# A change to a kernel

A Trainium2 kernel in Tile for eight cores. Each change is traced through the code before it is run; then its result is given, and at the end why.

## The inputs

From the reference program:

~~~python
kernel_name = 'mk_early_fusion_d1_tok_img768_r4_e32d27'
~~~

The reference program's inputs, by name, type and shape, before any split over the cores:

~~~text
x: bfloat16 [16, 3, 96, 96]
txt: bfloat16 [16, 32, 192]
L0_tok_W: bfloat16 [192, 768]
L0_tok_bias: bfloat16 [192]
L0_attn_qkv_w: bfloat16 [576, 192]
L0_attn_qkv_b: bfloat16 [576]
L0_attn_proj_w: bfloat16 [192, 192]
L0_attn_proj_b: bfloat16 [192]
L0_ffn_Wg: bfloat16 [192, 4]
L0_ffn_bg: bfloat16 [4]
L0_ffn_We: bfloat16 [4, 192, 8]
L0_ffn_be: bfloat16 [4, 8]
L0_ffn_W1: bfloat16 [4, 8, 192, 768]
L0_ffn_b1: bfloat16 [4, 8, 768]
L0_ffn_W2: bfloat16 [4, 8, 768, 192]
L0_ffn_b2: bfloat16 [4, 8, 192]
~~~

## The kernel

This version passes the check below.

~~~python
import contextlib
import concourse.bass as bass
from concourse import mybir
from concourse.masks import make_identity
from concourse.kernels.custom_comms.mesh import tile_mesh_allgather_device, tile_mesh_alltoall_device
BF = mybir.dt.bfloat16
F32 = mybir.dt.float32
ACT = mybir.ActivationFunctionType
ALU = mybir.AluOpType
AX = mybir.AxisListType
ALL = ("core_a", "core_b", "hbm")
GRP = [list(range(8))]
N = 68
def input_shard_spec():
    return {
        "x": (ALL, None, None, None),
        "txt": (ALL, None, None),
        "L0_ffn_We": (("core_a", "core_b"), None, None),
        "L0_ffn_be": (("core_a", "core_b"), None),
        "L0_ffn_W1": (("core_a", "core_b"), "hbm", None, None),
        "L0_ffn_b1": (("core_a", "core_b"), "hbm", None),
        "L0_ffn_W2": (("core_a", "core_b"), "hbm", None, None),
        "L0_ffn_b2": (("core_a", "core_b"), "hbm", None),
    }
def kernel(tc, ins, outs):
    nc = tc.nc
    ins = {k: v[tuple(slice(None) for _ in v.shape)] for k, v in ins.items()}
    out = outs[0][:, :, :]
    with tc.tile_pool(name="c", bufs=1) as cp, contextlib.ExitStack() as stack:
        ppl = stack.enter_context(tc.tile_pool(name="psl", bufs=1, space=bass.MemoryType.PSUM))
        with tc.tile_pool(name="ps", bufs=1, space=bass.MemoryType.PSUM) as pp:
            env = _body(nc, tc, ins, out, cp, pp, ppl, stack)
        with tc.tile_pool(name="ps2", bufs=1, space=bass.MemoryType.PSUM) as pp2:
            _experts(dict(env, pp2=pp2))
def _body(nc, tc, ins, out, cp, pp, ppl, stack):
    turn = [0, 0, None]
    def sm(shape, dt):
        k = turn[2]
        if k is None:
            k = turn[0]
            turn[0] ^= 1
        return (ppl if k else pp).tile(shape, dt, name="sm", tag=f"sm{k}", bufs=2)
    def big(shape, k=0):
        return pp.tile(shape, F32, name="big", tag=f"big{k}", bufs=1)
    x_sb = cp.tile([128, 2, 6, 96], BF, name="x_sb")
    tokw = cp.tile([96, 1792], BF, name="tokw")
    txb = cp.tile([96, 192], BF, name="txb")
    qw_in = cp.tile([96, 6, 192], BF, name="qw_in")
    wqkv = cp.tile([97, 2, 36, 32], BF, name="wqkv")
    pw_in = cp.tile([96, 2, 192], BF, name="pw_in")
    pwp = cp.tile([96, 2, 12, 32], BF, name="pwp")
    ident = cp.tile([128, 128], BF, name="ident")
    make_identity(nc, ident[:])
    nc.vector.memset(x_sb[:], 0.0)
    nc.vector.memset(txb[64:96], 0.0)
    nc.vector.memset(tokw[:, 1536:1792], 0.0)
    nc.sync.dma_start(out=tokw[:, 0:1536].rearrange("p (t k) -> p t k", t=2),
                      in_=ins["L0_tok_W"].rearrange("(t p) k -> p t k", p=96))
    for b in range(2):
        for c in range(3):
            for s in range(2):
                eng = nc.gpsimd if c == 2 else (nc.sync, nc.scalar)[s]
                dma = eng.dma_start(out=x_sb[64 * s + 16 * c:64 * s + 16 * c + 16, b, :, 0:96 - 8 * s],
                              in_=ins["x"][b, c].rearrange("(ph pi) w -> pi ph w", pi=16)[:, :, 8 * s:96])
                if eng is nc.sync:
                    x_dma = dma
        if b == 0:
            nc.scalar.dma_start(out=txb[0:64], in_=ins["txt"].rearrange("b n c -> (b n) c"))
    nc.vector.memset(wqkv[:], 0.0)
    nc.vector.memset(wqkv[96:97, 1, 12:25, 16:17], 1.0)
    nc.vector.memset(pwp[:], 0.0)
    nc.sync.dma_start(out=qw_in[:], in_=ins["L0_attn_qkv_w"].rearrange("(t p) c -> p t c", p=96))
    with tc.issue_after(x_dma.ins), nc.allow_non_contiguous_dma(reason="small biases"):
        nc.sync.dma_start(out=txb[64:65, :], in_=ins["L0_tok_bias"].unsqueeze(0))
        nc.sync.dma_start(out=wqkv[96:97, 1, :, 0:16], in_=ins["L0_attn_qkv_b"].rearrange("(o h d) -> o h d", o=1, d=16))
        nc.sync.dma_start(out=pw_in[:], in_=ins["L0_attn_proj_w"].rearrange("(t p) c -> p t c", p=96))
        last_dma = nc.sync.dma_start(out=pwp[:, :, 0, 16:17], in_=ins["L0_attn_proj_b"].rearrange("(t p o) -> p t o", p=96, o=1))
    nc.scalar.preload_act_table_set("natural_log_exp_and_others")
    sel = cp.tile([96, 2, N], BF, name="sel")
    nc.gpsimd.memset(sel[:], 0.0)
    for b in range(2):
        nc.gpsimd.affine_select(out=sel[32 * b:32 * b + 32, b], in_=sel[32 * b:32 * b + 32, b], compare_op=ALU.not_equal,
                                fill=1.0, base=36, pattern=[[-1, N]], channel_multiplier=1)
    sela = cp.tile([72, 2, N], BF, name="sela")
    nc.gpsimd.memset(sela[:], 0.0)
    for b in range(2):
        nc.gpsimd.tensor_copy(out=sela[:, b, 0:36], in_=ident[0:72, 36 * b:36 * b + 36])
    selb = cp.tile([96, 72], BF, name="selb")
    nc.vector.memset(selb[:], 0.0)
    nc.vector.memset(selb[64:65], 1.0)
    ones = cp.tile([128, 128], BF, name="ones")
    nc.vector.memset(ones[:], 1.0)
    bones = cp.tile([128, 4, 32], BF, name="bones")
    nc.vector.memset(bones[:], 0.0)
    for j in range(4):
        nc.vector.memset(bones[32 * j:32 * j + 32, j, :], 1.0)
    wpp = cp.tile([128, 3, 12, 32], BF, name="wpp")
    nc.vector.memset(wpp[:], 0.0)
    nident = cp.tile([N, N], BF, name="nident")
    nc.vector.tensor_scalar(out=nident[:], in0=ident[0:N, 0:N], scalar1=-1.0, scalar2=None, op0=ALU.mult)
    mxp, xms = [], []
    for b in range(2):
        t = cp.tile([N, 3, 4, 32], BF, name=f"mxp{b}")
        nc.vector.memset(t[:], 0.0)
        mxp.append(t)
        t = cp.tile([128, 2, 64], BF, name=f"xm_{b}")
        xms.append(t)
    xl = cp.tile([128, 2, 2, 4], BF, name="xl")
    w1 = cp.tile([128, 4, 2, 768], BF, name="w1")
    w2 = cp.tile([128, 4, 6, 192], BF, name="w2")
    b1t = cp.tile([128, 4, 6], BF, name="b1t")
    b2t = cp.tile([128, 4, 192], BF, name="b2t")
    b1r = cp.tile([128, 4, 768], BF, name="b1r")
    nc.gpsimd.memset(b1r[:], 0.0)
    one1 = cp.tile([128, 64], BF, name="one1")
    nc.gpsimd.memset(one1[:], 0.0)
    for p in (0, 64):
        nc.gpsimd.memset(one1[p:p + 1], 1.0)
    wr = cp.tile([128, 2, 13], BF, name="wr")
    nc.gpsimd.memset(wr[0:64, 1], 0.0)
    br = cp.tile([128, 13], BF, name="br")
    Wg, We, bg, be = ins["L0_ffn_Wg"], ins["L0_ffn_We"][0], ins["L0_ffn_bg"], ins["L0_ffn_be"][0]
    with tc.issue_after(last_dma.ins), nc.allow_non_contiguous_dma(reason="small router weights"):
        for e in range(0, 4, 2):
            nc.sync.dma_start(out=w1[:, e:e + 2, 0], in_=ins["L0_ffn_W1"][0, e:e + 2, 0:128].rearrange("e p m -> p e m"))
            for p in (0, 64):
                nc.sync.dma_start(out=w1[p:p + 64, e:e + 2, 1], in_=ins["L0_ffn_W1"][0, e:e + 2, 128:192].rearrange("e p m -> p e m"))
            nc.sync.dma_start(out=w2[:, e:e + 2], in_=ins["L0_ffn_W2"][0, e:e + 2].rearrange("e (p j) d -> p e j d", p=128))
        nc.sync.dma_start(out=b1t[:], in_=ins["L0_ffn_b1"][0].rearrange("e (p j) -> p e j", p=128))
        for p in (0, 64):
            nc.sync.dma_start(out=b1r[p:p + 1], in_=ins["L0_ffn_b1"][0:1])
        pid = nc.sync.partition_id()
        half = pid % 2
        other = (pid + 1) % 2
        g_own = pid // 2
        for k, p in ((0, 0), (1, 64)):
            r = slice(128 * k, 128 * k + 128 - p)
            nc.sync.dma_start(out=wr[p:128, k, 0:4], in_=Wg[r])
            nc.sync.dma_start(out=wr[p:128, k, 4:8], in_=We[r, bass.ds(half * 4, 4)])
            nc.sync.dma_start(out=wr[p:128, k, 8:12], in_=We[r, bass.ds(other * 4, 4)])
            nc.sync.dma_start(out=wr[p:128, k, 12:13], in_=Wg[r, bass.ds(g_own, 1)])
        nc.sync.dma_start(out=br[:, 0:4], in_=bg.unsqueeze(0).to_broadcast([128, 4]))
        nc.sync.dma_start(out=br[:, 4:8], in_=be[bass.ds(half * 4, 4)].unsqueeze(0).to_broadcast([128, 4]))
        nc.sync.dma_start(out=br[:, 8:12], in_=be[bass.ds(other * 4, 4)].unsqueeze(0).to_broadcast([128, 4]))
        nc.sync.dma_start(out=br[:, 12:13], in_=bg[bass.ds(g_own, 1)].unsqueeze(0).to_broadcast([128, 1]))
        nc.sync.dma_start(out=b2t[:].rearrange("p e d -> p (e d)"),
                          in_=ins["L0_ffn_b2"][0].rearrange("e d -> (e d)").unsqueeze(0).to_broadcast([128, 768]))
    b1f = cp.tile([128, 4, 6], F32, name="b1f")
    nc.gpsimd.tensor_copy(out=b1f[:], in_=b1t[:])
    eps5 = cp.tile([128, 1], F32, name="eps5")
    nc.vector.memset(eps5[:], 1e-5)
    tiny = cp.tile([128, 1], F32, name="tiny")
    nc.vector.memset(tiny[:], 1e-30)
    nhalf = cp.tile([128, 1], F32, name="nhalf")
    nc.vector.memset(nhalf[:], -0.5)
    wtok = cp.tile([128, 8, 192], BF, name="wtok")
    for hf in range(2):
        ps = sm([128, 4, 192], BF)
        for q in range(4):
            pj = hf * 4 + q
            for t in range(2):
                for s in range(2):
                    o = 768 * t + 8 * s + pj
                    nc.tensor.transpose(out=ps[64 * s:64 * s + 64, q, 96 * t:96 * t + 96],
                                        in_=tokw[:, o:o + 1009:16], identity=ident[0:96, 0:96])
        if hf == 0:
            nc.vector.tensor_copy(out=wtok[:, 0:4], in_=ps[:])
        else:
            nc.scalar.copy(out=wtok[:, 4:8], in_=ps[:])
    for k in range(2):
        ps = sm([96, 6, 96], BF)
        for t in range(6):
            nc.tensor.transpose(out=ps[:, t], in_=qw_in[:, t, 96 * k:96 * k + 96], identity=ident[0:96, 0:96])
        dst = wqkv[0:96, k, :, 0:16]
        src = ps[:].rearrange("p t (h d) -> p (t h) d", d=16)
        if k == 0:
            nc.vector.tensor_copy(out=dst, in_=src)
        else:
            nc.scalar.copy(out=dst, in_=src)
    def proj_prep():
        nc.gpsimd.tensor_copy(out=pwp[:, :, :, 0:16], in_=pw_in[:].rearrange("p t (h d) -> p t h d", d=16))
        ps = sm([128, 3, 2, 96], BF)
        for g in range(3):
            for t in range(2):
                nc.tensor.transpose(out=ps[:, g, t], in_=pwp[:, t, 4 * g:4 * g + 4].rearrange("p h d -> p (h d)"),
                                    identity=ident[0:96, 0:96])
        nc.scalar.copy(out=wpp[:, :, :, 0:16], in_=ps[:].rearrange("p g t (h d) -> p g (t h) d", d=16))
    cnt_u = [0]
    last_exp = [None]
    def ut(shape, dt, name):
        cnt_u[0] += 1
        return cp.tile(shape, dt, name=f"{name}_u{cnt_u[0]}")
    def layernorm(h, n, pool, diag):
        st6 = ut([n, 6], F32, name="st6")
        nc.vector.bn_stats(out=st6[:], in_=h)
        st = ut([n, 2], F32, name="st2")
        nc.vector.bn_aggr(out=st[:], in_=st6[:])
        r = ut([n, 1], F32, name="rs_r")
        t = ut([n, 1], F32, name="rs_t")
        if pool:
            nc.vector.tensor_scalar(out=t[:], in0=st[:, 1:2], scalar1=1e-5, scalar2=None, op0=ALU.add)
            nc.gpsimd.tensor_tensor(out=r[:], in0=t[:], in1=nhalf[0:n], op=ALU.pow)
        else:
            nc.scalar.activation(t[:], st[:, 1:2], ACT.Ln, bias=eps5[0:n])
            nc.scalar.activation(r[:], t[:], ACT.Exp, scale=-0.5)
        hc = ut([n, 192], BF, name="hc")
        if not diag:
            nc.vector.tensor_scalar(out=hc[:], in0=h, scalar1=st[:, 0:1], scalar2=r[:], op0=ALU.subtract, op1=ALU.mult)
            return hc
        def centre():
            nc.vector.tensor_scalar(out=hc[:], in0=h, scalar1=st[:, 0:1], scalar2=None, op0=ALU.subtract)
        def scale():
            dg = ut([n, n], BF, name="dg")
            nc.vector.tensor_scalar(out=dg[:], in0=ident[0:n, 0:n], scalar1=r[:], scalar2=None, op0=ALU.mult)
            return dg
        return hc, centre, scale
    xT = ut([97, 2, 2, N], BF, name="xT")
    nc.gpsimd.memset(xT[96:97, 1], 1.0)
    def normalised(h, n, lo, hi, pool):
        hc, centre, diag = layernorm(h, n, pool, True)
        centre()
        dg = diag()
        ps = sm([96, 2, n], F32)
        for k in range(2):
            nc.tensor.matmul(ps[:, k], hc[:, 96 * k:96 * k + 96], dg[:], start=True, stop=True)
        nc.vector.tensor_copy(out=xT[0:96, :, :, lo:hi], in_=ps[:].rearrange("p k (b n) -> p k b n", b=2))
    turn[2] = 1
    normalised(txb[0:64], 64, 36, 68, True)
    turn[2] = 0
    x_pj = x_sb[:].rearrange("p b ph (pw k) -> p (b ph pw) k", k=16)
    hp = sm([72, 192], F32)
    for pj in range(8):
        nc.tensor.matmul(hp[:], x_pj[:, :, pj], wtok[:, pj, :], start=(pj == 0), stop=False)
    nc.tensor.matmul(hp[:], selb[:], txb[:], start=False, stop=True)
    normalised(hp[:], 72, 0, 36, False)
    h_hi = ut([72, 192], BF, name="h_hi")
    h_lo = ut([72, 192], BF, name="h_lo")
    nc.scalar.copy(out=h_hi[:], in_=hp[:])
    nc.vector.tensor_tensor(out=h_lo[:], in0=hp[:], in1=h_hi[:], op=ALU.subtract)
    qkb = ut([128, 2, 3, 2, N], BF, name="qk")
    for b in range(2):
        turn[2] = b
        for z in range(2):
            ps = sm([128, 3, N], F32)
            for g in range(3):
                for k in range(2):
                    nc.tensor.matmul(ps[:, g], wqkv[0:96 + k, k, 12 * z + 4 * g:12 * z + 4 * g + 4].rearrange("p h d -> p (h d)"),
                                     xT[0:96 + k, k, b], start=(k == 0), stop=(k == 1))
            (nc.vector.tensor_copy, nc.scalar.copy)[z](out=qkb[:, z, :, b], in_=ps[:])
    Xs = [cp.tile([128, 2, 8, 64], BF, name=f"X_{b}") for b in range(2)]
    XLt = cp.tile([128, 2, 16, 8], BF, name="XL")
    nc.gpsimd.memset(XLt[:], 0.0)
    XL = XLt[:, :, 8:16]
    rec = [cp.tile([64, 8, 192], BF, name=f"rec{b}") for b in range(2)]
    recl_t = cp.tile([64, 8, 192], BF, name="recl")
    nc.gpsimd.memset(recl_t[:], 0.0)
    recl = recl_t[0:8]
    allo = [cp.tile([n, 8, 192], BF, name=f"allo{n}_{b}") for b, n in enumerate((64, 64, 8))]
    shared = [t[:] for t in (*Xs, *rec)] + [XL, recl] + [t[:] for t in allo]
    cc = stack.enter_context(tc.collective(replica_groups=GRP, shared_outs=shared, sems=len(shared) + 2))
    sems = list(cc.sems)
    def send(dst, src, **pattern):
        s = sems.pop(0)
        inc = cc.remote_dma_broadcast_einops(dst, src, remote_sem=s, **pattern)
        cc.wait_inc(s, inc, acquire=[dst])
    h1s = []
    SYNC = mybir.DependencyInfo(mybir.DependencyClass.Sync, mybir.DependencyReason.DATA)
    def image(b):
        qb, kb = qkb[:, 0, :, b], qkb[:, 1, :, b]
        def scores(lh, rh, jj, rows=16):
            t = big([128, 2, 512], jj)
            for j2 in range(2):
                j = jj * 2 + j2
                for g in range(3):
                    nc.tensor.matmul(t[0:N, j2, g * N:(g + 1) * N], lh[32 * j:32 * j + rows, g, :],
                                     rh[32 * j:32 * j + rows, g, :], start=True, stop=True)
            return t[0:N, :, 0:3 * N].rearrange("p j (g m) -> p j g m", m=N)
        def attend(E, o_ps):
            for j in range(4):
                nc.tensor.matmul(o_ps[32 * j:32 * j + 32, 1, :], ones[0:N, 0:32],
                                 E[:, j, :, :].rearrange("p g n -> p (g n)"), start=True, stop=True)
            for j in range(4):
                for g in range(3):
                    h = g * 4 + j
                    nc.tensor.matmul(o_ps[32 * j:32 * j + 32, 0, g * N:(g + 1) * N], v[:, h, :], E[:, j, g, :],
                                     start=True, stop=True)
            lz = ut([128, 3 * N], F32, name="lz")
            nc.scalar.activation(lz[:], o_ps[:, 1], ACT.Ln)
            return o_ps, lz
        def factors(o_ps, lz):
            rz = ut([128, 3 * N], F32, name="rz")
            nc.scalar.activation(rz[:], lz[:], ACT.Exp, scale=-1.0)
            return o_ps, rz
        def attend_q(E):
            o_ps = sm([128, 420], F32)
            zq = o_ps[0:N, 408:420]
            def sums(js):
                for j in js:
                    for g in range(3):
                        h = g * 4 + j
                        nc.tensor.matmul(zq[:, h:h + 1], E[:, j, g, :], ones[0:N, 0:1], start=True, stop=True)
            def products(js):
                for j in js:
                    for g in range(3):
                        h = g * 4 + j
                        nc.tensor.matmul(o_ps[32 * j:32 * j + 32, g * N:(g + 1) * N], v[:, h, :], E[:, j, g, :],
                                         start=True, stop=True)
            sums((0, 1))
            products((0, 1))
            sums((2, 3))
            products((2, 3))
            rzq = ut([N, 12], BF, name="rzq")
            with nc.allow_low_precision("softmax factors in bf16"):
                nc.vector.reciprocal(out=rzq[:], in_=zq)
            oc = ut([128, 3 * N], F32, name="oc")
            nc.scalar.copy(out=oc[:], in_=o_ps[:, 0:204])
            return o_ps, oc, rzq
        def spread(o_ps, oc, rzq):
            rzb = o_ps[:, 204:408]
            for j in range(4):
                for g in range(3):
                    h = g * 4 + j
                    nc.tensor.matmul(rzb[32 * j:32 * j + 32, g * N:(g + 1) * N], rzq[:, h:h + 1].to_broadcast([N, 32]),
                                     nident[:], start=True, stop=True)
            return oc, rzb
        def scaled_q(oc, rzb):
            o = ut([128, 3, N], BF, name="oT")
            nc.vector.scalar_tensor_tensor(out=o[:].rearrange("p g n -> p (g n)"), in0=rzb, scalar=-1.0, in1=oc[:],
                                           op0=ALU.mult, op1=ALU.mult)
            return o
        def scaled(o_ps, rz):
            o = ut([128, 3, N], BF, name="oT")
            nc.vector.tensor_tensor(out=o[:].rearrange("p g n -> p (g n)"), in0=o_ps[:, 0], in1=rz[:], op=ALU.mult)
            return o
        for jj in range(2):
            S = scores(qb, kb, jj)
            nc.vector.tensor_reduce(out=mxp[b][:, :, 2 * jj:2 * jj + 2, 16].rearrange("p g j -> p j g"), in_=S,
                                    op=ALU.max, axis=AX.X)
            yield
        v = ut([N, 12, 32], BF, name="v")
        def values():
            v_ps = sm([N, 384], F32)
            for k in range(2):
                nc.tensor.matmul(v_ps[:], xT[0:96 + k, k, b], wqkv[0:96 + k, k, 24:36].rearrange("p h d -> p (h d)"),
                                 start=(k == 0), stop=(k == 1))
            nc.scalar.copy(out=v[:].rearrange("p h d -> p (h d)"), in_=v_ps[:])
        if b == 0:
            values()
            yield
        mt = sm([128, 3, N], F32)
        for g in range(3):
            nc.tensor.matmul(mt[:, g], mxp[b][:, g].rearrange("p j d -> p (j d)"), nident[:], start=True, stop=True)
        q2 = ut([128, 3, N], BF, name="q2")
        nc.vector.tensor_tensor(out=q2[:], in0=mt[:], in1=qb, op=ALU.add)
        yield
        if b == 1:
            values()
            yield
        E1 = ut([N, 4, 3, N], BF, name="E1")
        for jj in range(2):
            ST = scores(kb, q2, jj, 17)
            nc.scalar.activation(E1[:, 2 * jj:2 * jj + 2], ST, ACT.Exp, scale=0.25)
            yield
        o1 = attend(E1, sm([128, 2, 3 * N], F32))
        if b == 1:
            yield
        o1 = factors(*o1)
        if b == 0:
            proj_prep()
        yield
        oT = scaled(*o1)
        yield
        pj_ps = sm([128, 3, N], F32)
        for go in range(3):
            for g in range(3):
                nc.tensor.matmul(pj_ps[:, go], wpp[:, g, 4 * go:4 * go + 4].rearrange("p h d -> p (h d)"), oT[:, g],
                                 start=(g == 0), stop=(g == 2))
        pjf = pj_ps[:].rearrange("p g n -> p (g n)")
        sq = ut([128, 3 * N], BF, name="sq")
        nc.scalar.activation(sq[:], pjf, ACT.Square)
        yield
        ss = sm([128, 3 * N], F32)
        nc.tensor.matmul(ss[:], bones[:].rearrange("p j d -> p (j d)"), sq[:], start=True, stop=True)
        ln2 = ut([128, 3 * N], F32, name="ln2")
        nc.scalar.activation(ln2[:], ss[:], ACT.Ln, bias=tiny[:])
        rn = ut([128, 3 * N], F32, name="rn")
        nc.scalar.activation(rn[:], ln2[:], ACT.Exp, scale=-0.5)
        yield
        sT = ut([128, 3, N], BF, name="sT")
        nc.vector.scalar_tensor_tensor(out=sT[:].rearrange("p g n -> p (g n)"), in0=rn[:], scalar=1e12, in1=pjf,
                                       op0=ALU.min, op1=ALU.mult)
        yield
        E2 = ut([N, 4, 3, N], BF, name="E2")
        mx2 = ut([N, 4, 3], BF, name="mx2")
        S2s = [scores(sT, sT, jj) for jj in range(2)]
        X2s = [ut([N, 2, 3, N], BF, name="X2") for _ in range(2)]
        def again(jj):
            Ds = []
            for j in (2 * jj, 2 * jj + 1):
                D = sm([128, 3, N], F32)
                for g in range(3):
                    m = nc.tensor.matmul(D[0:N, g], sT[32 * j:32 * j + 16, g], sT[32 * j:32 * j + 16, g],
                                         start=(g == 0), stop=False)
                Ds.append(D)
            fence = nc.sync.nop()
            tc.add_manual_dep(fence.ins, m.ins.name, SYNC, reason="row tiles of one bank")
            return Ds, fence
        def exps(jj, Ds, fence):
            for j2, D in enumerate(Ds):
                for g in range(3):
                    m = nc.tensor.matmul(D[0:N, g], mx2[:, 2 * jj + j2, g:g + 1].to_broadcast([N, N]), nident[:],
                                         start=False, stop=(g == 2))
                    if j2 == 0 and g == 0:
                        tc.add_manual_dep(m.ins, fence.ins.name, SYNC, reason="row tiles of one bank")
            for j2, D in enumerate(Ds):
                last_exp[0] = nc.scalar.activation(X2s[jj][:, j2], D[0:N], ACT.Exp, scale=10.0)
        def row_max(jj):
            nc.vector.tensor_reduce(out=mx2[:, 2 * jj:2 * jj + 2], in_=S2s[jj], op=ALU.max, axis=AX.X)
        def masked(jj):
            nc.vector.scalar_tensor_tensor(out=E2[:, 2 * jj:2 * jj + 2].rearrange("p j g n -> p j (g n)"),
                                           in0=S2s[jj].rearrange("p j g n -> p j (g n)"), scalar=0.0,
                                           in1=X2s[jj][:].rearrange("p j g n -> p j (g n)"), op0=ALU.is_ge, op1=ALU.mult)
        D0 = again(0)
        yield
        row_max(0)
        yield
        row_max(1)
        turn[2] = 1 - b
        if b == 0:
            D1 = again(1)
        yield
        exps(0, *D0)
        turn[2] = 1 - b
        if b == 1:
            D1 = again(1)
        yield
        exps(1, *D1)
        if b == 1:
            nc.scalar.preload_act_table_set("gelu_and_others")
        yield
        masked(0)
        yield
        masked(1)
        yield
        if b == 0:
            o_ps = sm([128, 2, 3 * N], F32)
        bank = sm([128, 512], F32)
        p2 = bank[0:N, 0:192]
        for i, (lh, rh) in enumerate(((sel[:, b], txb[:]), (sela[:, b], h_hi[:]), (sela[:, b], h_lo[:]))):
            nc.tensor.matmul(p2, lh, rh, start=(i == 0), stop=False)
        yield
        if b == 0:
            o2 = factors(*attend(E2, o_ps))
        else:
            o2 = attend_q(E2)
        yield
        if b == 0:
            o2T = scaled(*o2)
        yield
        def norm():
            return layernorm(p2, N, b == 1, True)
        def keep():
            h1 = cp.tile([N, 192], F32, name=f"h1_{b}")
            nc.scalar.copy(out=h1[:], in_=p2)
            h1s.append(h1)
        def turned(hc, ps):
            return [(hc[:, 0:128], ps[:, 0])] + [(hc[:, 128:192], ps[p:p + 64, 1]) for p in (0, 64)]
        def message(ps):
            nc.vector.tensor_copy(out=xms[b][:].rearrange("p k (q i) -> p k i q", i=4),
                                  in_=ps[:, :, 0:64].rearrange("p k (i q) -> p k i q", i=4))
            nc.vector.tensor_copy(out=xl[:, :, b], in_=ps[:, :, 64:68])
        if b == 1:
            yield bank, lambda: spread(*o2), scaled_q, norm, keep, turned, message
        for g in range(3):
            nc.tensor.matmul(p2, o2T[:, g], wpp[:, g, :, 0:16], start=False, stop=(g == 2))
        yield
        hc, centre, diag = norm()
        yield
        centre()
        dg = diag()
        yield
        keep()
        yield
        turn[2] = 1
        ps = sm([128, 2, N], F32)
        for lh, o in turned(hc, ps):
            nc.tensor.matmul(o, lh, dg[:], start=True, stop=True)
        message(ps)
        send(Xs[0][:], xms[0][:], repeat="R p t n -> S p t R n")
        yield
    images = [image(0), image(1)]
    def step(b):
        turn[2] = b
        return next(images[b])
    order = {mybir.EngineType.PE, mybir.EngineType.Activation, mybir.EngineType.DVE, mybir.EngineType.SP, mybir.EngineType.Pool}
    with tc.manual_schedule(engines=order):
        for b in (0, 0, 0, 1, 0, 1, 0, 0, 0, 1, 1, 1, 0, 1, 0, 1, 0, 1, 0):
            step(b)
        for b in (0, 1, 0, 0, 0, 0, 0, 0, 0, 1, 0, 1, 0, 0, 1, 1, 0, 1, 0, 0, 1, 1, 0, 1, 1, 1, 1, 1, 1):
            step(b)
        tail = step(1)
    turn[2] = None
    return locals()
def _experts(env):
    (nc, tc, send, Xs, XL, XLt, rec, recl, recl_t, allo, xms, xl, wr, br, w1, w2, b1f, b1r, one1, b2t, ident, h1s, last_exp, pp2,
     ut, cp, out) = (env[k] for k in (
        "nc tc send Xs XL XLt rec recl recl_t allo xms xl wr br w1 w2 b1f b1r one1 b2t ident h1s last_exp pp2 "
        "ut cp out").split())
    late_bank, spread, scaled_q, norm, keep, turned, message = env["tail"]
    wpp = env["wpp"]
    resl = cp.tile([8, 192], F32, name="resl")
    ring = [pp2.tile([128, 512], F32, name=f"bank{i}") for i in range(6)]
    ring.append(env["ppl"].tile([128, 512], F32, name="bank6", tag="sm1", bufs=2))
    NT = 4
    halves = [slice(0, 64), slice(64, 128)]
    hT = cp.tile([128, NT, 6, 576], BF, name="hT")
    acc = ut([128, 9, 192], F32, name="acc")
    snd = ut([128, 9, 192], BF, name="snd")
    bacc = ut([128, 4, 192], F32, name="bacc")
    gate = [ut([128, 4 + b, 4], F32, name="gate") for b in range(2)]
    def logits(b):
        def make(bank):
            parts = [[], []]
            for i in range(4 + b):
                for k, h in ((0, 0), (0, 1), (1, 1)):
                    lh = Xs[b][halves[h], k].rearrange("p r n -> p (r n)")[:, i:512:4] if i < 4 else XLt[halves[h], k].rearrange("p r f -> p (r f)")
                    parts[h].append((64, lh, wr[halves[h], k], bank[:, 13 * i:13 * i + 13], None))
            return parts, lambda: step_chain(b, lp=bank[:, 0:13 * (4 + b)].rearrange("p (t c) -> p t c", c=13))
        unit(make)
        gate_at[b] = max(lanes) + (9500 if b else 4000)
    def gates(b):
        t = 4 + b
        lp = yield
        L = ut([128, t, 13], F32, name="L")
        nc.vector.tensor_tensor(out=L[:], in0=lp, in1=br[:].unsqueeze(1).to_broadcast([128, t, 13]), op=ALU.add)
        LE, LG, LO = L[:, :, 4:12], L[:, :, 0:4], L[:, :, 12]
        Z = ut([128, t, 9], F32, name="Z")
        emx = ut([128, t], F32, name="emx")
        nc.vector.tensor_reduce(out=emx[:], in_=LE, op=ALU.max, axis=AX.X)
        cg = ut([128, t, 4, 4], BF, name="cg")
        nc.vector.tensor_tensor(out=cg[:], in0=LG.unsqueeze(2).to_broadcast([128, t, 4, 4]),
                                in1=LG.unsqueeze(3).to_broadcast([128, t, 4, 4]), op=ALU.is_gt)
        yield
        nc.vector.tensor_tensor(out=Z[:, :, 0:8], in0=LE, in1=emx[:].unsqueeze(2).to_broadcast([128, t, 8]), op=ALU.subtract)
        cgc = ut([128, t, 4], F32, name="cgc")
        nc.vector.tensor_reduce(out=cgc[:], in_=cg[:], op=ALU.add, axis=AX.X)
        og = ut([128, t, 4], F32, name="og")
        nc.vector.tensor_tensor(out=og[:], in0=LG, in1=LO.unsqueeze(2).to_broadcast([128, t, 4]), op=ALU.is_gt)
        yield
        top = ut([128, t, 4], F32, name="top")
        nc.vector.scalar_tensor_tensor(out=top[:], in0=cgc[:], scalar=2.0, in1=LG, op0=ALU.is_lt, op1=ALU.mult)
        ogc = ut([128, t], F32, name="ogc")
        nc.vector.tensor_reduce(out=ogc[:], in_=og[:], op=ALU.add, axis=AX.X)
        tsum = ut([128, t], F32, name="tsum")
        nc.vector.tensor_reduce(out=tsum[:], in_=top[:], op=ALU.add, axis=AX.X)
        yield
        nc.vector.scalar_tensor_tensor(out=Z[:, :, 8], in0=LO, scalar=2.0, in1=tsum[:], op0=ALU.mult, op1=ALU.subtract)
        cmp = ut([128, t, 8, 8], BF, name="cmp")
        nc.vector.tensor_tensor(out=cmp[:], in0=LE.unsqueeze(2).to_broadcast([128, t, 8, 8]),
                                in1=LE.unsqueeze(3).to_broadcast([128, t, 8, 8]), op=ALU.is_gt)
        yield
        cnt = ut([128, t, 8], F32, name="cnt")
        nc.vector.tensor_reduce(out=cnt[:], in_=cmp[:], op=ALU.add, axis=AX.X)
        yield
        T = ut([128, t, 9], F32, name="T")
        nc.scalar.activation(T[:], Z[:], ACT.Tanh, scale=0.5)
        yield
        den = ut([128, t, 8], F32, name="den")
        nc.vector.tensor_scalar(out=den[:], in0=T[:, :, 0:8], scalar1=-1.0, scalar2=1.0, op0=ALU.mult, op1=ALU.add)
        gg = ut([128, t], F32, name="gg")
        nc.vector.tensor_scalar(out=gg[:], in0=T[:, :, 8], scalar1=0.5, scalar2=0.5, op0=ALU.mult, op1=ALU.add)
        yield
        rden = ut([128, t, 8], F32, name="rden")
        nc.vector.reciprocal(out=rden[:], in_=den[:])
        gg2 = ut([128, t], F32, name="gg2")
        nc.vector.scalar_tensor_tensor(out=gg2[:], in0=gg[:], scalar=1e-6, in1=gg[:], op0=ALU.is_ge, op1=ALU.mult)
        yield
        ex = ut([128, t, 8], F32, name="ex")
        nc.vector.scalar_tensor_tensor(out=ex[:], in0=T[:, :, 0:8], scalar=1.0, in1=rden[:], op0=ALU.add, op1=ALU.mult)
        gg3 = ut([128, t], F32, name="gg3")
        nc.vector.scalar_tensor_tensor(out=gg3[:], in0=ogc[:], scalar=2.0, in1=gg2[:], op0=ALU.is_lt, op1=ALU.mult)
        es = ut([128, t, 8], F32, name="es")
        nc.vector.scalar_tensor_tensor(out=es[:], in0=cnt[:], scalar=4.0, in1=ex[:], op0=ALU.is_lt, op1=ALU.mult)
        yield
        ssum = ut([128, t], F32, name="ssum")
        nc.vector.tensor_reduce(out=ssum[:], in_=es[:], op=ALU.add, axis=AX.X)
        yield
        rsum = ut([128, t], F32, name="rsum")
        nc.vector.reciprocal(out=rsum[:], in_=ssum[:])
        ge = ut([128, t, 4], F32, name="ge")
        nc.vector.tensor_tensor(out=ge[:], in0=es[:, :, 0:4], in1=rsum[:].unsqueeze(2).to_broadcast([128, t, 4]), op=ALU.mult)
        yield
        ge2 = ut([128, t, 4], F32, name="ge2")
        nc.vector.scalar_tensor_tensor(out=ge2[:], in0=ge[:], scalar=1e-6, in1=ge[:], op0=ALU.is_ge, op1=ALU.mult)
        nc.vector.tensor_tensor(out=gate[b][:], in0=ge2[:], in1=gg3[:].unsqueeze(2).to_broadcast([128, t, 4]), op=ALU.mult)
        for i in range(4 - 4 * b):
            pr = ut([128, 4, 192], F32, name="pr")
            nc.gpsimd.tensor_tensor(out=pr[:], in0=b2t[:], in1=gate[b][:, i].unsqueeze(2).to_broadcast([128, 4, 192]), op=ALU.mult)
            nc.gpsimd.tensor_tensor(out=pr[:, 0:2], in0=pr[:, 0:2], in1=pr[:, 2:4], op=ALU.add)
            nc.gpsimd.tensor_tensor(out=bacc[:, i], in0=pr[:, 0], in1=pr[:, 1], op=ALU.add)
        if b:
            ripe.append(1)
        yield
    def second_biases():
        for i in (4, 0, 1, 2, 3):
            p0 = 64 * (i == 4)
            for e in range(4):
                add(acc, 4 + i, b2t[p0:, e], gate[1][p0:, i, e:e + 1], p0)
                yield
    touched = set()
    def add(dst, t, src, g, p0):
        if t in touched:
            nc.vector.scalar_tensor_tensor(out=dst[p0:, t], in0=src, scalar=g, in1=acc[p0:, t], op0=ALU.mult, op1=ALU.add)
        else:
            touched.add(t)
            nc.vector.tensor_scalar(out=dst[p0:, t], in0=src, scalar1=g, scalar2=None, op0=ALU.mult)
    biases = second_biases()
    ripe = []
    def step_biases(n=1):
        for _ in range(n if ripe else 0):
            next(biases, None)
    lanes = [0, 0]
    events = []
    def put(t, fn):
        events.append((t, len(events), fn))
    SYNC = mybir.DependencyInfo(mybir.DependencyClass.Sync, mybir.DependencyReason.DATA)
    LAG = 600
    units = [0]
    when, bank_free, act_free, gate_at = {}, [0] * 8, [0], [0, 0]
    def unit(make, gives=None, cost=0, b=None):
        n = units[0] % len(ring)
        bank = ring[n][:]
        parts, done = make(bank)
        fence = []
        units[0] += 1
        unit_n = units[0] - 1
        t = max(lanes[0], bank_free[n])
        for hf in range(2):
            if hf == 1:
                if not parts[1]:
                    break
                t = max(lanes[1], t + LAG)
            for i, (cols, lh, rh, o, need) in enumerate(parts[hf]):
                def go(lh=lh, rh=rh, o=o, need=need, st=(hf == 0 and i == 0), lead=(hf == 1 and i == 0),
                       sp=(hf == int(len(parts[1]) > 0) and i == len(parts[hf]) - 1),
                       end=(hf == 0 and len(parts[1]) > 0 and i == len(parts[0]) - 1)):
                    assert need is None or need in ready, need
                    m = nc.tensor.matmul(o, lh, rh, start=st,
                                         stop=sp)
                    if end:
                        n = nc.sync.nop()
                        tc.add_manual_dep(n.ins, m.ins.name, SYNC, reason="row tiles of one bank")
                        fence.append(n.ins.name)
                    if st and unit_n == 5:
                        tc.add_manual_dep(m.ins, warmed[-1], SYNC, reason="row tiles of one bank")
                    if lead:
                        tc.add_manual_dep(m.ins, fence[0], SYNC, reason="row tiles of one bank")
                t = max(t, when.get(need, 0))
                put(t, go)
                t += cols
            lanes[hf] = t
        put(t - 1, done)
        if gives:
            t = act_free[0] = max(act_free[0], t + 330) + cost
            when[gives] = t + 100
        elif b is not None:
            t = max(t, gate_at[b]) + 1130
        bank_free[n] = t + 100
    def aside(fn):
        put(lanes[0], fn)
    ready = set()
    def w_first(r, e, k, j):
        return w1[r, e, k, :].rearrange("p (m j) -> p j m", j=6)[:, j]
    def first(s, b, e, j):
        def make(bank):
            last = int((s, j) != (0, 0) and lanes[1] - lanes[0] < (1300 if s == 7 or s < 2 else 2300))
            parts = [[(512, w_first(r, e, k, j), Xs[b][r, k].rearrange("p r (q i) -> p i (r q)", i=4), bank, None)
                      for k in ((0, 1) if h == last else (0,))] for h, r in enumerate(halves)]
            def done():
                nc.scalar.activation(hT[:, s % NT, j, 0:512], bank, ACT.Gelu, bias=b1f[:, e, j:j + 1])
                ready.add((s, j))
            return parts, done
        unit(make, (s, j), 1370 if s < 2 else 1113)
    def first_rest(s, e):
        def make(bank):
            parts = [[(64, w_first(r, e, k, j), XL[r, k].rearrange("p r f -> p (r f)"), bank[:, 64 * j:64 * j + 64], None)
                      for j in range(6) for k in ((0, 1) if h == j % 2 else (0,))] for h, r in enumerate(halves)]
            for j in range(6):
                h = j % 2 ^ 1
                parts[h].append((64, b1r[halves[h], e].rearrange("p (m j) -> p j m", j=6)[:, j], one1[halves[h]],
                                 bank[:, 64 * j:64 * j + 64], None))
            def done():
                nc.scalar.activation(hT[:, s % NT, :, 512:576], bank[:, 0:384].rearrange("p (j n) -> p j n", n=64), ACT.Gelu)
                ready.add((s, 6))
            return parts, done
        unit(make, (s, 6), 800)
    def second(s, b, e, i):
        lo, p0 = (128 * i, 0) if i < 4 else (448, 64)
        t = 4 * b + i
        def make(bank):
            yp = bank[:, 0:192]
            parts = [[(192, hT[r, s % NT, j, lo:lo + 128], w2[r, e, j], yp, (s, 6) if i == 4 and j == 0 else (s, j))
                      for j in range(6)] for r in halves]
            def done():
                if e == 3 and b == 1:
                    step_biases(20)
                add(acc if e < 3 else snd, t, yp[p0:], gate[b][p0:, i, e:e + 1], p0)
                if b == 0 and e == 2:
                    nc.gpsimd.tensor_tensor(out=acc[:, t], in0=acc[:, t], in1=bacc[:, i], op=ALU.add)
            return parts, done
        unit(make, b=b)
    def give(b, lo=0, hi=4):
        if b < 2:
            send(rec[b][16 * lo:16 * hi], snd[:, 4 * b + lo:4 * b + hi], rearrange="R (S a) b c -> S (b a) R c")
        else:
            send(recl, snd[64:128, 8], rearrange="R (S a) c -> S a R c")
    def collect(b, lo=0, hi=64):
        k = 64 if hi - lo == 8 else hi
        def make(bank):
            yo = bank[:, 0:192]
            src = (*rec, recl_t)[b]
            parts = [[(192, ident[lo:k], src[lo:k, r], yo, None) for r in range(8)], []]
            def done():
                fin = ut([64, 192], BF, name="fin")
                nc.vector.tensor_tensor(out=fin[lo:hi], in0=yo[lo:hi], in1=(h1s[b] if b < 2 else resl)[lo:hi], op=ALU.add)
                send(allo[b][lo:hi], fin[lo:hi], repeat="R p f -> S p R f")
                ov = out.rearrange("(r b) n c -> b n r c", b=2)
                if b == 2:
                    for bb in range(2):
                        outs_.append((nc.scalar, ov[bb, 64:68], allo[b][4 * bb:4 * bb + 4]))
                else:
                    outs_.append((nc.sync, ov[b, lo:hi], allo[b][lo:hi]))
            return parts, done
        unit(make)
    def warm(h, n):
        m = nc.tensor.matmul(ring[4 + h][:, 0:n], xms[0][halves[h]].rearrange("p t n -> p (t n)"), w1[halves[h], 0, 0, 0:n],
                             start=True, stop=True)
        if h:
            nop = nc.sync.nop()
            tc.add_manual_dep(nop.ins, m.ins.name, SYNC, reason="row tiles of one bank")
            warmed.append(nop.ins.name)
    def late_spread():
        oz.append(spread())
    def late_rows():
        o2T = scaled_q(*oz[0])
        for g in range(3):
            nc.tensor.matmul(late_bank[0:68, 0:192], o2T[:, g], wpp[:, g, :, 0:16], start=False, stop=(g == 2))
        hc, centre, diag = norm()
        centre()
        late.extend((hc, diag()))
    def late_message():
        hc, dg = late
        ps = late_bank[:, 192:328].rearrange("p (k n) -> p k n", k=2)
        for lh, o in turned(hc, ps):
            nc.tensor.matmul(o, lh, dg[:], start=True, stop=True)
        message(ps)
        send(Xs[1][:], xms[1][:], repeat="R p t n -> S p t R n")
        send(XL, xl[:].rearrange("p t b q -> p t (b q)"), repeat="R p t q -> S p t R q")
    def late_residual():
        keep()
        for b in range(2):
            nc.gpsimd.dma_start(out=resl[4 * b:4 * b + 4], in_=h1s[b][64:68])
    late, warmed, oz = [], [], []
    outs_ = []
    chains = [gates(0), gates(1)]
    started = set()
    for c in chains:
        next(c)
    def step_chain(b, n=1, lp=None):
        if lp is not None:
            started.add(b)
        if b not in started:
            return
        for _ in range(n):
            try:
                chains[b].send(lp)
            except StopIteration:
                return
    firsts = [(e + 4 * b, b, e, j) for b in range(2) for e in range(4) for j in range(6)]
    todo, count = [], 0
    CAP = 9
    put(1, lambda: [warm(1, 512), warm(1, 512)])
    put(2, late_spread)
    while firsts or todo:
        T = lanes[0]
        s_ = firsts[0][0] if firsts else 8
        want = bool(firsts) and len(todo) < (CAP if s_ < 5 else 13) and act_free[0] < lanes[1] + 1700
        if firsts and todo and todo[0][0] + NT <= firsts[0][0]:
            want = False
        can = bool(todo)
        if can:
            s, b, e, i = todo[0]
            can = when[s, 5] <= T + (1800 if s == 0 else 960) and (i < 4 or when[s, 6] <= T) and T + 2904 >= gate_at[b]
        if firsts and (want or not can) and (not todo or todo[0][0] + NT > firsts[0][0]) and not (can and s_ < 5 and act_free[0] > lanes[1] + 200):
            s, b, e, j = firsts.pop(0)
            first(s, b, e, j)
            if b == 1 and j == 1:
                first_rest(s, e)
            if j == 5:
                todo += [(s, b, e, i) for i in ((0, 1, 2, 3) if b == 0 else (4, 0, 1, 2, 3))]
            if (s, j) == (0, 0):
                put(1023, late_rows)
                lanes[:] = [v + 400 for v in lanes]
                logits(0)
            if (s, j) == (0, 2):
                put(max(lanes), late_message)
                lanes[:] = [v + 200 for v in lanes]
            if (s, j) == (0, 2):
                put(max(lanes), lambda: step_chain(0, 4))
            if (s, j) == (0, 4):
                put(max(lanes), lambda: step_chain(0, 20))
            if (s, j) == (2, 2):
                put(max(lanes), late_residual)
            if (s, j) == (2, 1):
                logits(1)
        else:
            u = todo.pop(0)
            second(*u)
            if u[1:] == (0, 3, 3):
                put(max(lanes), lambda: give(0))
                count = 1
            if u[1:] == (1, 3, 1):
                put(max(lanes), lambda: give(1, 0, 2))
            if u[1:] == (1, 3, 4):
                put(max(lanes), lambda: give(2))
            if u[1:] == (0, 3, 3):
                put(lanes[0] - 1, lambda: step_chain(1, 40))
        aside(lambda n=units[0] % 2: (step_chain(1), step_biases(n)))
        if count:
            count += 1
            if count == 9:
                collect(0)
            if count == 24:
                aside(lambda: outs_[0][0].dma_start(out=outs_[0][1], in_=outs_[0][2]))
    put(max(lanes), lambda: give(1, 2, 4))
    lanes[:] = [max(lanes) + 1] * 2
    collect(2, 0, 8)
    lanes[:] = [max(lanes) + 1] * 2
    collect(1, 0, 32)
    lanes[:] = [max(lanes) + 1] * 2
    collect(1, 32, 64)
    with tc.manual_schedule(engines={mybir.EngineType.PE, mybir.EngineType.Activation, mybir.EngineType.DVE, mybir.EngineType.SP,
                                     mybir.EngineType.Pool}), \
            tc.issue_after(last_exp[0].ins):
        for _, _, fn in sorted(events, key=lambda v: v[:2]):
            fn()
        for eng, o, i in outs_[1:]:
            eng.dma_start(out=o, in_=i)
~~~

## The check

Each version is built for the chip and then run in the instruction-level simulator with its race detector on. The run must end, and the outputs must be finite and agree with the reference within bounds. A version can fail by a data race, a semaphore race, a deadlock, NaN or inf, wrong values, a read of memory that it has not written, or a refusal by the build. The simulator fills memory that was never written with NaN and refuses most reads of bytes that still belong to an earlier tile. Tile gives a tile its slot at its first write; tiles of one tag take their slots in the order in which the code first writes them, while other ready work may be reordered; a deadlock over slots is found when the kernel is built. The race detector takes semaphore waits and drains, with what follows from them, as order. Queue order serves between TensorE's matmuls and transposes, except in the row-tile case below; on another engine it does not order a compute instruction's write after an earlier compute instruction's read, whatever the distance. It also counts as data races, when nothing orders them, two engines on one PSUM bank and 32-partition quadrant, reads included; two matmuls from different row tiles of one tiling mode into one bank and quadrant; and two Pool instructions in which different Q7 cores both read or both write the same 16 partitions, the cores being counted from each operand's start partition. A wait on an engine's compute instruction covers its earlier compute instructions. Most reads of SBUF or PSUM bytes last written under another tensor's name are refused, padding included.

## Change 1, to the kernel above

~~~diff
--- before.py
+++ after.py
@@ -292,8 +292,11 @@
             nc.scalar.activation(rz[:], lz[:], ACT.Exp, scale=-1.0)
             return o_ps, rz
         def attend_q(E):
-            o_ps = sm([128, 420], F32)
-            zq = o_ps[0:N, 408:420]
+            turn[2] = 0
+            o_ps = sm([128, 204], F32)
+            turn[2] = 1
+            zs = sm([128, 216], F32)
+            zq = zs[0:N, 204:216]
             def sums(js):
                 for j in js:
                     for g in range(3):
@@ -314,9 +317,9 @@
                 nc.vector.reciprocal(out=rzq[:], in_=zq)
             oc = ut([128, 3 * N], F32, name="oc")
             nc.scalar.copy(out=oc[:], in_=o_ps[:, 0:204])
-            return o_ps, oc, rzq
-        def spread(o_ps, oc, rzq):
-            rzb = o_ps[:, 204:408]
+            return zs, oc, rzq
+        def spread(zs, oc, rzq):
+            rzb = zs[:, 0:204]
             for j in range(4):
                 for g in range(3):
                     h = g * 4 + j
@@ -454,8 +457,7 @@
         else:
             o2 = attend_q(E2)
         yield
-        if b == 0:
-            o2T = scaled(*o2)
+        o2T = scaled(*o2) if b == 0 else scaled_q(*spread(*o2))
         yield
         def norm():
             return layernorm(p2, N, b == 1, True)
@@ -470,7 +472,7 @@
                                   in_=ps[:, :, 0:64].rearrange("p k (i q) -> p k i q", i=4))
             nc.vector.tensor_copy(out=xl[:, :, b], in_=ps[:, :, 64:68])
         if b == 1:
-            yield bank, lambda: spread(*o2), scaled_q, norm, keep, turned, message
+            yield bank, o2T, norm, keep, turned, message
         for g in range(3):
             nc.tensor.matmul(p2, o2T[:, g], wpp[:, g, :, 0:16], start=False, stop=(g == 2))
         yield
@@ -506,7 +508,7 @@
      ut, cp, out) = (env[k] for k in (
         "nc tc send Xs XL XLt rec recl recl_t allo xms xl wr br w1 w2 b1f b1r one1 b2t ident h1s last_exp pp2 "
         "ut cp out").split())
-    late_bank, spread, scaled_q, norm, keep, turned, message = env["tail"]
+    late_bank, o2T, norm, keep, turned, message = env["tail"]
     wpp = env["wpp"]
     resl = cp.tile([8, 192], F32, name="resl")
     ring = [pp2.tile([128, 512], F32, name=f"bank{i}") for i in range(6)]
@@ -739,10 +741,7 @@
             nop = nc.sync.nop()
             tc.add_manual_dep(nop.ins, m.ins.name, SYNC, reason="row tiles of one bank")
             warmed.append(nop.ins.name)
-    def late_spread():
-        oz.append(spread())
     def late_rows():
-        o2T = scaled_q(*oz[0])
         for g in range(3):
             nc.tensor.matmul(late_bank[0:68, 0:192], o2T[:, g], wpp[:, g, :, 0:16], start=False, stop=(g == 2))
         hc, centre, diag = norm()
@@ -760,7 +759,7 @@
         keep()
         for b in range(2):
             nc.gpsimd.dma_start(out=resl[4 * b:4 * b + 4], in_=h1s[b][64:68])
-    late, warmed, oz = [], [], []
+    late, warmed = [], []
     outs_ = []
     chains = [gates(0), gates(1)]
     started = set()
@@ -780,7 +779,6 @@
     todo, count = [], 0
     CAP = 9
     put(1, lambda: [warm(1, 512), warm(1, 512)])
-    put(2, late_spread)
     while firsts or todo:
         T = lanes[0]
         s_ = firsts[0][0] if firsts else 8
~~~

### Trace

1. The hunks, in order.
 - `attend_q`: one tile `o_ps` [128,420] becomes `o_ps` [128,204] under `turn[2] = 0` (tag sm0, pool `pp`) and `zs` [128,216] under `turn[2] = 1` (tag sm1, pool `ppl`); `zq` moves to `zs[0:N, 204:216]`.
 - `spread`: takes `zs`; `rzb` is `zs[:, 0:204]`.
 - Image 1's step after `attend_q` now runs `scaled_q(*spread(*o2))`, giving `o2T`.
 - The tail yield carries `bank, o2T, norm, keep, turned, message`, and `_experts` unpacks the same.
 - `late_spread`, `oz` and `put(2, late_spread)` go; `late_rows` uses `o2T`.

2. Names and tuple lengths. The yield has six values and the unpack has six names. `late_rows` closes over `o2T` of `_experts`. The only users of `spread`, `scaled_q` and `oz` were `late_spread` and the removed first line of `late_rows`. In `image`, `o2T` is assigned for both values of b. `turn` is the list of `_body`, changed in place. No name is left dangling.

3. Which step is which? Image 0 makes 26 yields. The first list gives it 11 steps and the second 15, which is 26. Image 1 gets 8 and 14, which is 22, and `tail = step(1)` is its 23rd. Its yields are: scores 1-2, mt 3, values 4, E1 5-6, attend 7, factors 8, scaled 9, pj 10, ss 11, sT 12, again(0) 13, row_max 14-15, exps(0) with again(1) 16, exps(1) 17, masked 18-19, bank 20, `attend_q` 21, scaled 22, tail 23. The new spread therefore runs in step 22, inside `_body`, with `pp` still open.

4. Can the slots deadlock? The relevant order is 0:24, 0:25, 1:15, 1:16, 0:26, 1:17 to 1:22, then the tail.
 - sm1, two slots: image 1's D0 pair holds both from 1:13 and is last read by the exps in 1:16. At 0:26 `ps` takes one slot, last read by `message` in the same step. At 1:20 `bank` takes the other. At 1:21 `zs` needs the slot of `ps`, already released in code order.
 - sm0, two slots: image 0's `o_ps` is read last in 0:21 and its `bank` in 0:25 (`keep`). D1 of image 1 takes both at 1:16 and is read last in 1:17. At 1:21 `o_ps` finds both free.
 - Every wait points to an earlier line, so manual order on the engines closes no cycle.

5. Does `turn[2]` left at 1 disturb a later tile? After `attend_q`, image 1 calls `sm` no more: `late_message` carves its `ps` from `late_bank`. `turn[2] = None` follows. Nothing is rerouted.

6. `bank6`, tag sm1, is first written by unit 6. By then sm1 holds `bank` (used until the late events) and `zs`, last read by `scaled_q` in 1:22. The slot of `zs` is released before any expert event in code order, earlier than the old `o_ps`, which lived until `late_rows`. No slot wait becomes circular.

7. Can `o_ps` in `pp` be overwritten by a `pp2` bank? `pp` closes after `_body`, and the six ring banks take its six banks (sm0 two, big0 two, big1 two; with the two of `ppl`, 8). The only reader of `o_ps` is `nc.scalar.copy(out=oc[:], in_=o_ps[:, 0:204])`, in 1:21. The value handed onward is `zs`, in `ppl`. The first write to a ring bank on that address waits for the tile's release, which Tile derives from all its accessors. `late_rows` touches no `pp` tile: `o2T` is SBUF and `late_bank` is sm1.

8. Are all bytes that are read written? `products` for j=0..3, g=0..2 writes partitions 32j..32j+31, columns 68g..68g+67, so 128 × 204 is covered; the copy reads exactly that. `sums` writes `zs[0:68, 204+h]` for h=0..11, the 12 columns the reciprocal reads. `spread` writes 128 × 204 of `zs` before `scaled_q` reads it. No unwritten word is touched; 216 × 4 = 864 bytes fits one bank.

9. PSUM order within `zs`. PE writes the sums, DVE reads `zq`, PE writes `rzb` into the same bank and quadrants, then DVE reads. The spread matmuls read `rzq`, the output of the reciprocal, so they wait for the DVE read. `scaled_q` reads what they write. In `o_ps` the sole pair is PE then ACT, a read after write. ACT's copy and DVE's reciprocal now sit in different banks, so that pairing cannot collide.

10. Row tiles and accumulate flags. Every matmul in `sums`, `products` and `spread` contracts over 68 partitions from partition 0, so all use the same row position. The Trainium skill's PSUM page says a first matmul clears written bits of its bank and quadrants, not data. Each matmul here has start and stop both true, so no partial sum is lost. Image 1's D1 used 32-row tiles in sm0 earlier, but ACT's exps read them before the release that lets `o_ps` in.

11. Do the removed event and its neighbours carry a needed wait? `late_spread` held only twelve matmuls on `o_ps`. The two `warm` calls write `ring[5]`, and their nop is still waited on by unit 5. Unit 0 starts at time 0, before them, on `ring[0]`. The row-tile fences of `unit` are untouched, so no fence disappears.

12. Operands and values. `scaled_q` takes one PSUM input (`rzb`) and one SBUF input (`oc`), meeting the skill's limit of one PSUM tensor input on VectorE. `nident` gives −1/z and scalar −1.0 restores the sign. `late_rows` accumulates into `late_bank` with `start=False`; that bank's started group from 1:20 is alone there, since `zs` and `o_ps` have other banks. The late matmuls still finish with stop at g=2.

13. Weighing. Engines may idle longer at 1:22, a matter of time only. The riskiest new access is `o_ps` in a pool that closes before the experts start; it closes because the ACT copy into `oc` is its last use and `spread` works on `zs` in `ppl`. Slots, writes, order and names all close. The forecast is a pass.

Verdict before the run: it passes the check (chance of passing: 88 in 100).

### Result

The version passed the check.

## Why change 1 passed

A near version deadlocked:

~~~text
concourse.bass_interp.DeadlockException: Deadlock detected!
Core 0, ins I-755, BassTilePoolBoundary (release boundary of pool ps) from kernel.py::31 deadlocked waiting for instruction I-780, InstMatmult from kernel.py::325 to complete in instruction I-755
Core 0, ins I-755, BassTilePoolBoundary (release boundary of pool ps) from kernel.py::31 deadlocked waiting for instruction I-781, InstMatmult from kernel.py::325 to complete in instruction I-755
Core 0, ins I-755, BassTilePoolBoundary (release boundary of pool ps) from kernels/kernel.
~~~

From that version to this one:

~~~diff
--- before.py
+++ after.py
@@ -293,6 +293,7 @@
             return o_ps, rz
         def attend_q(E):
+            turn[2] = 0
             o_ps = sm([128, 204], F32)
-            turn[2] = 0
+            turn[2] = 1
             zs = sm([128, 216], F32)
             zq = zs[0:N, 204:216]
@@ -457,6 +458,5 @@
             o2 = attend_q(E2)
         yield
-        if b == 0:
-            o2T = scaled(*o2)
+        o2T = scaled(*o2) if b == 0 else scaled_q(*spread(*o2))
         yield
         def norm():
@@ -473,5 +473,5 @@
             nc.vector.tensor_copy(out=xl[:, :, b], in_=ps[:, :, 64:68])
         if b == 1:
-            yield bank, lambda: spread(*o2), scaled_q, norm, keep, turned, message
+            yield bank, o2T, norm, keep, turned, message
         for g in range(3):
             nc.tensor.matmul(p2, o2T[:, g], wpp[:, g, :, 0:16], start=False, stop=(g == 2))
@@ -509,5 +509,5 @@
         "nc tc send Xs XL XLt rec recl recl_t allo xms xl wr br w1 w2 b1f b1r one1 b2t ident h1s last_exp pp2 "
         "ut cp out").split())
-    late_bank, spread, scaled_q, norm, keep, turned, message = env["tail"]
+    late_bank, o2T, norm, keep, turned, message = env["tail"]
     wpp = env["wpp"]
     resl = cp.tile([8, 192], F32, name="resl")
@@ -742,8 +742,5 @@
             tc.add_manual_dep(nop.ins, m.ins.name, SYNC, reason="row tiles of one bank")
             warmed.append(nop.ins.name)
-    def late_spread():
-        oz.append(spread())
     def late_rows():
-        o2T = scaled_q(*oz[0])
         for g in range(3):
             nc.tensor.matmul(late_bank[0:68, 0:192], o2T[:, g], wpp[:, g, :, 0:16], start=False, stop=(g == 2))
@@ -763,5 +760,5 @@
         for b in range(2):
             nc.gpsimd.dma_start(out=resl[4 * b:4 * b + 4], in_=h1s[b][64:68])
-    late, warmed, oz = [], [], []
+    late, warmed = [], []
     outs_ = []
     chains = [gates(0), gates(1)]
@@ -783,5 +780,4 @@
     CAP = 9
     put(1, lambda: [warm(1, 512), warm(1, 512)])
-    put(2, late_spread)
     while firsts or todo:
         T = lanes[0]
~~~

The place most likely to break is a PSUM tile of pool `ps` touched after that pool closes. `_body` ends inside `with tc.tile_pool(name="ps", ...) as pp`; `kernel` then opens `ps2` on the freed banks and calls `_experts`.

In the near version `turn[2] = 0` stood just before `zs = sm([128, 216], F32)`, so `zs` had tag `sm0` in `pp`, while `spread` ran in `late_spread`, at `put(2, late_spread)`. The message says the release boundary of `ps`, I-755, waits for matmuls I-780 and I-781, both from line 325. Counted from the hunk headers, that line of the near version is the matmul of `spread`. They cannot issue: the manual order puts unit 0's first matmul (time 0) and the `warm` calls (time 1) before them on TensorE, and those write `ring` banks that likely need the boundary. The message prints only the boundary's side of that cycle.

Two edits meet it here, and by the code each should be enough. `turn[2] = 1` gives `zs` tag `sm1` in `ppl`, which outlives `ps`. `o2T = scaled(*o2) if b == 0 else scaled_q(*spread(*o2))` runs the matmuls at image 1's step 22, before the close. `o_ps` now lies in `pp`, but its last reader is `nc.scalar.copy(out=oc[:], in_=o_ps[:, 0:204])`, in step 21.

The message shows the release of `ps` waiting for these two matmuls. That a pool's release waits for every access to its tiles follows from Tile making a tile's release depend on all its accessors. Either edit alone: not run.

On a chip. No chip run of this version is shown, and a pass in the simulator leaves that open.

The trace in hindsight. Steps 3 and 7 decided it: step 3 places `spread` in image 1's step 22 with `pp` still open, and step 7 shows that nothing of `pp` is used by `_experts`. The counts hold on recounting: 11 and 15 steps for image 0, 8 and 14 for image 1 with `tail` as the 23rd, and 2 + 2 + 2 banks in `pp` with 2 in `ppl`. The pass settles, for this build, the slot order of step 4 and the `bank6` reuse of step 6.

To carry over. When a PSUM tile is split and its use moved between phases, find for each piece the pool its tag selects and check that its last access is issued before that pool closes, above all where a manual order puts the next pool's writes ahead on the same engine.
